# A change to a kernel

A Trainium2 kernel in raw Bass. Each change is traced through the code before it is run; then its result is given, and at the end why.

## The inputs

The reference program's inputs, by name, type and shape:

~~~text
x: float32 [6250, 128]
src: int32 [206250]
dst: int32 [206250]
edge_type_9: int32 [206250]
L0_gnn_W: float32 [128, 128]
L0_gnn_b: float32 [128]
L1_gnn_W_msg: float32 [128, 128]
L1_gnn_b_msg: float32 [128]
L1_gnn_edge_embed: float32 [9, 128]
L1_gnn_W_ih: float32 [384, 128]
L1_gnn_W_hh: float32 [384, 128]
L1_gnn_b_ih: float32 [384]
L1_gnn_b_hh: float32 [384]
~~~

## The kernel

This version passes the check below. Parts that the changes do not touch are left out, as marked.

~~~python
import numpy as np
from contextlib import ExitStack, contextmanager
import concourse.bass as bass
from concourse import mybir
F32, F16, BF16, I32 = mybir.dt.float32, mybir.dt.float16, mybir.dt.bfloat16, mybir.dt.int32
ALU = mybir.AluOpType
ACT = mybir.ActivationFunctionType
AX = mybir.AxisListType.X
N, D, E, TYPES = 6250, 128, 206250, 9
LO = 125
BLOCKS = N // LO
EPS = 1e-5
P = slice(0, LO)
CB = 2
CH = CB * LO
CHUNKS = N // CH
WIN = 2
CHWIN = LO
EDGES_MAX = 128
EDGE = 3 * EDGES_MAX
TA, TB = 3, 3
SLOTS = BLOCKS + TB
WCOLS = WIN * SLOTS
CUTS = (0, 31, 62, 93, CHWIN)
BATCHES = len(CUTS) - 1
BATCH = max(b - a for a, b in zip(CUTS, CUTS[1:]))
QUOTA = 25
# ... lines 28 to 32 left out
RAW = 6
FRING = 6
PARTE = E // LO
HEADS, HLEN = 3125, 66
HPART = HEADS // LO
PAIRS = (CHUNKS + 1) // 2
PNODES = 2 * WIN
REACH = [HLEN + 64 * k for k in range(PNODES)]
# ... lines 41 to 43 left out
STEPS = [(0, 1), (1, 3), (3, 7), (7, 10), (10, PAIRS)]
MAXSTEP = 4
FIRSTHEADS = 13
# ... lines 47 to 52 stand in the diff
XB = BLOCKS // XP
TBATCHES = BLOCKS // TBATCH
# ... lines 55 to 58 left out
SIGNED = [(q, k) for q in range(PAIRS) for k in range(1, PNODES) if PNODES * q + k < BLOCKS]
# ... lines 60 to 75 left out
class Chain:
    def __init__(self, eng, sem):
        self.eng, self.sem, self.base, self.k = eng, sem, 0, 0
    def did(self, ins):
        ins.then_inc(self.sem, 1)
        self.k += 1
        return ins
    def wait(self, but=0):
        self.eng.wait_ge(self.sem, self.base + self.k - but)
    def wait_to(self, k):
        self.eng.wait_ge(self.sem, self.base + k)
    @contextmanager
    def loop(self, i, times, steps):
        before = self.base + self.k
        self.base, self.k = before + steps * i, 0
        yield
        assert self.k == steps, (self.k, steps)
        self.base, self.k = before + steps * times, 0
def over_tiles(eng, body, chain=None, steps=0):
# ... lines 95 to 101 left out
def positive(eng, sem, value):
    if not isinstance(value, int) or value > 0:
        eng.wait_ge(sem, value)
def spread(a, shape):
    return a.unsqueeze(2).broadcast_to(shape)
def gnn(nc, x, edges, dst, dst_heads, w0t, b0, wmt, bm, emb, wiht, whht, bih, bhh, out):
    ctx = ExitStack()
    sems = {name: ctx.enter_context(nc.semaphore(name)) for name in SEMAPHORES}
    def sem(name):
        return sems[name]
# ... lines 112 to 115 left out
    with ctx:
        adj_d = dram("adjacency", (CHUNKS, 128, BLOCKS * CH), F16)
        h1T_d = dram("h1_turned", (CHUNKS, 128, CH), F32)
# ... lines 119 to 121 left out
        x_sb = sb("x_sb", [128, BLOCKS, D], F32)
# ... lines 123 to 128 left out
        HOT = 128 + WCOLS
# ... lines 130 to 132 left out
        combo = hot[:, :, :, 128:HOT]
# ... lines 134 to 136 left out
        fields = sb("fields", [128, FRING, 5, EDGES_MAX], F16)
# ... lines 138 to 141 left out
        iota_w = sb("iota_w", [128, WCOLS], F16)
        iota_lo = sb("iota_lo", [128, 128], F16)
        iota_row = sb("iota_row", [128, LO + 1], F16)
        iota_t = sb("iota_t", [128, 1 + WIN, TB], F16)
        ident = sb("ident", [128, 128], F32)
        identh = sb("identh", [128, 128], F16)
        nidenth = sb("nidenth", [128, 128], F16)
        ones = sb("ones", [128, 128], F32)
        onesh = sb("onesh", [128, 1], F16)
        iota_s = sb("iota_s", [128, PAIRS + 1], F16)
        onesb = sb("onesb", [128, LO], BF16)
        b_parts = sb("b_parts", [128, CB, D], BF16)
# ... lines 154 to 185 left out
        least = sb("least", [128, 1], F32)
# ... lines 187 to 191 left out
        aggr = sb("aggr", [128, CH], F32)
        hst = sb("hst", [128, CH], F32)
# ... lines 194 to 222 left out
        tri, at = carve(early, at, 128)
# ... lines 224 to 226 left out
        raw_dst, at = carve(early.bitcast(I32), 0, PARTE + 1)
        unsorted = early[:, at:at + PARTE // 2].bitcast(F16)
        at += PARTE // 2
        h0 = tabs[1][:, :].bitcast(F32).rearrange("p (b f) -> p b f", f=D)
        rz, at = carve(early, at, 2, CH)
        msgs, at = carve(early, at, CH)
        nin, at = carve(early, at, CH)
# ... lines 234 to 239 stand in the diff
        counted_v = counted_n.rearrange("p (h n) -> p h n", n=CH)
        ps = ctx.enter_context(nc.psum_tensor("ps", [128, 8, 512], F32))
# ... lines 242 to 246 left out
        psRZ = [ps[:, 3 * a, 0:CH] for a in range(2)]
        psN = ps[:, 1, :].rearrange("p (a n) -> p a n", a=2)[:, :, 0:CH]
        psO = ps[P, 2, 0:CB * D].rearrange("p (b f) -> p b f", f=D)
# ... lines 250 to 255 left out
        out_v = out.rearrange("(p b) f -> p b f", p=LO)
# ... lines 257 to 264 left out
        rows_in, erows_in, diag, same, lower, sums, before = (cut(k, 128) for k in range(7))
# ... lines 266 to 295 left out
        def blocks(q):
            return slice(CB * q, CB * q + CB)
# ... lines 298 to 301 left out
        def chunk(m):
            return (CHUNKS - 2, CHUNKS - 1)[m] if m < 2 else m - 2
# ... lines 304 to 311 left out
        def sync_prepare(sp):
            sp.dma_start(heads_i[:, :], dst_heads).then_inc(sem("heads_in"), 16)
            for to, a in ((wm_sb[:, :], wmt), (bm_sb[:, :], bm.partition_broadcast(128)), (embs[:, :], emb),
                          (b0_sb[:, :], b0.partition_broadcast(128)), (bg_i[:, :], bih), (bg_h[:, :], bhh)):
                sp.dma_start(to, a).then_inc(sem("weights_in"), 16)
            sp.wait_ge(sem("ends_set"), 1)
# ... lines 318 to 325 left out
            sp.dma_start(w0_sb[:, :], w0t).then_inc(sem("later_in"), 16)
        def sync_build(sp):
            for c in range(CHUNKS):
                if c >= 2:
                    sp.wait_ge(sem("hst"), c - 1)
                    sp.dma_start(h1T_d[c - 2], hst[:, :]).then_inc(sem("h1T_out"), 16)
                sp.wait_ge(sem("evac"), UNITS * (c + 1))
                par = c % 2
                if c < CHUNKS - 2:
# ... lines 335 to 337 left out
                    sp.dma_start(adj_d[c, LO:128, 0:first], ring[LO:128, par, BLOCKS * CH:SLOTS * CH])\
                      .then_inc(sem(f"adj_out{par}"), 16)
# ... lines 340 to 369 stand in the diff
                q, s = chunk(m), slot(m)
                for j, (a, b) in enumerate(PARTS):
                    sp.wait_ge(sem("used1"), 4 * (m - 2) + j + 1)
# ... lines 373 to 410 stand in the diff
            gp.iota(iota_row[:, :], [[1, LO + 1]], base=KEY, channel_multiplier=0, allow_small_or_imprecise_dtypes=True)
            gp.iota(iota_w[:, :].rearrange("p (d n) -> p d n", d=WIN), [[BLOCKS, WIN], [1, SLOTS]], base=0,
                    channel_multiplier=0, allow_small_or_imprecise_dtypes=True)
            gp.iota(iota_t[:, 0, :], [[1, TA]], base=KEY, channel_multiplier=0, allow_small_or_imprecise_dtypes=True)
            gp.iota(iota_t[:, 1:1 + WIN, :], [[TB, WIN], [1, TB]], base=0, channel_multiplier=0,
                    allow_small_or_imprecise_dtypes=True).then_inc(sem("consts"), 1)
# ... lines 417 to 422 left out
            def run_edges(g):
                gp.wait_ge(sem("run_i"), step_of(g) + 1)
                positive(gp, sem("fields"), g - RAW + 1)
                gp.indirect_dma_start(raw[P, g % RAW, :], None, edges.rearrange("(a n) k -> a (n k)", a=1),
                                      bass.IndirectOffsetOnAxis(run_i[P, g:g + 1], 1)).then_inc(sem(f"runs_in{g % RAW}"), 16)
# ... lines 428 to 437 left out
        def search_heads(v, ch):
# ... lines 439 to 459 left out
            v.tensor_copy(totals[P, :], psCnt[:, PAIRS:PAIRS + 1].broadcast_to([LO, PAIRS])).then_inc(sem("totals"), 1)
            v.wait_ge(sem("counted"), 1)
            ch.did(v.tensor_scalar(row[P, :], psCnt[:, 0:PAIRS], -1.0, 0.0, ALU.add, ALU.max))
            ch.wait()
# ... lines 464 to 470 stand in the diff
            for j in range(JUNK):
                positive(v, sem(f"signs{j}"), len(range(j, signed, JUNK)))
        def search_runs(v, ch, m):
            a, b = STEPS[m]
            n, whole = b - a, min(b, BLOCKS // PNODES)
            v.wait_ge(sem(f"cand_in{m}"), 16 * n)
            ch.did(v.tensor_tensor(below[P, 0:n, :], cand[P, a:b, 0:HLEN], spread(thr[P, a:b], [LO, n, HLEN]), ALU.is_lt))
            ch.wait()
            ch.did(v.tensor_reduce(cnt[P, 0:n], below[P, 0:n, :], AX, ALU.add))
            ch.wait()
            firsts = starts[P, PNODES * a:BLOCKS:PNODES][:, 0:n]
            ch.did(v.tensor_tensor(firsts, row[P, a:b], cnt[P, 0:n], ALU.add))
            signed_waits(v, *max((q, k) for q, k in SIGNED if q < b))
            others = starts[P, PNODES * a:PNODES * whole].rearrange("p (q k) -> p q k", k=PNODES)[:, :, 1:PNODES]
            ch.did(v.scalar_tensor_tensor(others, node_sums[P, a:whole, :], 0.5, row_half[P, a:whole, :], ALU.mult, ALU.add))
            if whole < b:
                ch.did(v.scalar_tensor_tensor(starts[P, PNODES * whole + 1:BLOCKS].unsqueeze(1),
                                              node_sums[P, whole:b, 0:BLOCKS - PNODES * whole - 1], 0.5,
                                              row_half[P, whole:b, 0:BLOCKS - PNODES * whole - 1], ALU.mult, ALU.add))
            ch.wait()
            runs = slice(2 * a, min(2 * b, CHUNKS))
            v.tensor_scalar(run_i[P, runs], starts[P, 0:BLOCKS:WIN][:, runs], 3.0, None, ALU.mult).then_inc(sem("run_i"), 1)
        def unpack_steps(v, ch, g, n):
            at, to = slice(g % RAW, g % RAW + n), slice(g % FRING, g % FRING + n)
# ... lines 495 to 517 left out
            v.scalar_tensor_tensor(f_col, t_n, float(BLOCKS), e_src, ALU.mult, ALU.add).then_inc(sem("fields"), n)
# ... lines 519 to 521 left out
                pass
        def vector_prepare(v, ch):
# ... lines 524 to 535 stand in the diff
            ch.did(v.tensor_copy(b_parts[0:1, 0, :], b0_sb[0:1, :]))
            ch.did(v.tensor_copy(bias_high.bitcast(BF16)[:, 0:D], b0_sb[:, :]))
# ... lines 538 to 556 left out
        def row_stats(v, ch, k, a, b):
            v.wait_ge(sem(f"x_in{k}"), 32)
            for n in range(k * XB + a, k * XB + b):
                ch.did(v.bn_stats(xst[P, n, :], x_sb[P, n, :]))
        def join_stats(v, ch):
# ... lines 562 to 565 left out
            ch.wait(but=1)
            ch.did(v.scalar_tensor_tensor(xdif[P, :], xdif[P, :], D / 4.0, xdif[P, :], ALU.mult, ALU.mult))
            ch.did(v.tensor_scalar(nmean[P, :], xsum[P, :], -0.5, None, ALU.mult))
            ch.wait(but=1)
# ... lines 570 to 589 left out
        def check_sorted(v, ch):
            v.wait_ge(sem("dst_in"), 16)
            ch.did(v.tensor_tensor(unsorted[P, :], raw_dst[P, 1:PARTE + 1], raw_dst[P, 0:PARTE], ALU.is_lt))
            ch.wait()
            ch.did(v.tensor_reduce(flags[P, 1:2], unsorted[P, :], AX, ALU.max))
        def scale_rows(v, ch):
# ... lines 596 to 598 left out
            v.scalar_tensor_tensor(a0[P, :], deg[P, :], 1.0, a0[P, :], ALU.max, ALU.mult).then_inc(sem("a_square"), 1)
# ... lines 600 to 607 left out
            v.tensor_tensor(c0[P, :], nmean[P, :], a0[P, :], ALU.mult).then_inc(sem("scale0"), 1)
# ... lines 609 to 613 left out
        def low_rows(v, t):
            at = slice(TBATCH * t, TBATCH * t + TBATCH)
            v.wait_ge(sem("tab0_hi"), t + 1)
            v.scalar_tensor_tensor(tabv[0][P, at, 1, :], h0[P, at, :], 0.0, tabv[0][P, at, 0, :], ALU.max,
                                   ALU.subtract).then_inc(sem("tab0"), 1)
        def onehots(v, ch, c, b):
# ... lines 620 to 625 left out
            else:
                positive(v, sem("spent"), (BATCHES - 1) * before + k + 1)
            n = CUTS[b + 1] - CUTS[b]
            at = slice(CUTS[b], CUTS[b + 1])
            lo2, col2 = (mch[:, par, k, at, :] for k in range(2))
            even = LO + 1
            ch.did(v.tensor_tensor(
                lohot[:, s, 0:n, 0:even].rearrange("p k (a t) -> p k a t", t=2),
# ... lines 634 to 647 stand in the diff
                            iota_t[:, :, :].unsqueeze(1).broadcast_to([128, n, 1 + WIN, TB]),
                            mch_s[:, par, :, at, :].rearrange("p m k t -> p k m t"),
                            ALU.is_equal).then_inc(sem("onehot"), 1)
        def post0_x_vector(v, ch, k):
            v.wait_ge(sem("psX"), k + 1)
            v.tensor_tensor(x_sb[P, blocks(k), :], psX, x_sb[P, blocks(k), :], ALU.add).then_inc(sem("x1"), 1)
# ... lines 654 to 660 left out
        def post0_norm_vector(v, ch, k):
# ... lines 662 to 664 left out
            v.scalar_tensor_tensor(pnm[P, :], pmv[P, :, 0], -1.0, prs[P, :], ALU.mult, ALU.mult).then_inc(sem("pnm"), 1)
        def vector_build(v, ch):
            for c in range(CHUNKS):
# ... lines 668 to 670 left out
                for b in range(BATCHES):
                    onehots(v, ch, c, b)
                    if c >= 2 and (BATCHES * (c - 2) + b) % AHEAD == 0:
# ... lines 674 to 679 stand in the diff
                            search_runs(v, ch, 2)
                            unpack(v, ch, 1, 2)
                        if b == 2:
                            row_stats(v, ch, 4, 0, XB)
                            join_stats(v, ch)
                            search_runs(v, ch, 3)
                        if b == 3:
                            search_runs(v, ch, 4)
                            scale_rows(v, ch)
# ... lines 689 to 704 stand in the diff
        def add_counts(v, m, j):
            a, b = (CH * k for k in PARTS[j])
# ... lines 707 to 716 left out
        def post1_gate_vector(v, ch, m):
            v.wait_ge(sem("psN"), m + 1)
            v.wait_ge(sem("r"), m + 1)
            positive(v, sem("nn"), m)
            ch.did(v.scalar_tensor_tensor(nin, psN[:, 1, :], bg_h[:, 2:3], rz[:, 0, :], ALU.add, ALU.mult))
            ch.wait()
            v.tensor_tensor(nin, nin, psN[:, 0, :], ALU.add).then_inc(sem("nin"), 1)
        def post1_state_vector(v, ch, m):
            v.wait_ge(sem("z"), m + 1)
            v.wait_ge(sem("nn"), m + 1)
            positive(v, sem("psO"), m)
            ch.did(v.tensor_tensor(hnew, h1c[:, m % 2, :], nn, ALU.subtract))
            ch.wait()
# ... lines 730 to 735 stand in the diff
            v.tensor_tensor(x_sb[P, blocks(q), :], psO, x_sb[P, blocks(q), :], ALU.add).then_inc(sem("result"), 1)
        def fold_counts(v, ch, to, other):
            ch.did(v.tensor_tensor(counted_v[P, :, 0:to], counted_v[P, :, 0:to], counted_v[P, :, other:other + to],
# ... lines 739 to 750 left out
        def vector_layer1(v, ch):
            last = CHUNKS - 1
            v.wait_ge(sem("built"), UNITS * CHUNKS)
            add_counts(v, 0, 0)
            post0_x_vector(v, ch, last)
# ... lines 756 to 762 stand in the diff
                parts = [divmod(i, 4) for i in range(counted, to)]
                counted = to
                add_counts(v, *parts[0])
                add_counts(v, *parts[1])
                post1_gate_vector(v, ch, m - 1)
                add_counts(v, *parts[2])
# ... lines 769 to 774 stand in the diff
            fold_counts(v, ch, 124, 126)
            fold_counts(v, ch, 62, 64)
            post1_gate_vector(v, ch, last - 1)
            fold_counts(v, ch, 32, 32)
            post1_state_vector(v, ch, last - 1)
            compare_degrees(v, ch)
            post1_out_vector(v, last - 1)
# ... lines 782 to 788 stand in the diff
            for k in range(1, PNODES):
                if (q, k) not in SIGNED:
                    continue
                made, j = divmod(SIGNED.index((q, k)), JUNK)
                positive(act, sem(f"signs{j}"), made)
                act.activation(signs[P, j, 0:REACH[k]], cand[P, q, 0:REACH[k]], ACT.Sign, bias=thr_sign[P, q, k:k + 1],
                               scale=-2.0, accum_out=node_sums[P, q, k - 1:k]).then_inc(sem(f"signs{j}"), 1)
        def row_keys(act, g, n):
            at, to = slice(g % RAW, g % RAW + n), slice(g % FRING, g % FRING + n)
# ... lines 798 to 802 left out
        def turn_scalar_steps(act, g):
            par = g % 2
            act.wait_ge(sem("turned"), g + 1)
            positive(act, sem("onehot"), BATCHES * (g - 1))
# ... lines 807 to 809 left out
            act.activation(mch[:, par, 1, :, :], spread(psTurn[:, 1, :], [128, CHWIN, 2]), ACT.Copy,
                           bias=-float(place * WIN * BLOCKS)).then_inc(sem("mch_keys"), 1)
# ... lines 812 to 824 left out
        def evacuate(act, c, u):
# ... lines 826 to 829 left out
            to = lambda k, banks, m: adj[c % 2][:, :, k:k + banks * m].rearrange("p h (b x) -> p h b x", b=banks)
# ... lines 831 to 852 left out
        def post0_aggr_scalar(act, k):
            act.wait_ge(sem("used0"), k + 1)
            positive(act, sem("psX"), k)
            act.activation(by_block(aggr[:, :]), by_node(psD[k % 2]), ACT.Relu, scale=1.0 / HSCALE)\
               .then_inc(sem("aggr"), 1)
# ... lines 858 to 867 left out
        def post0_h1_half(act, k, j):
            ins = act.activation(h1s[P, j, :], x_sb[P, CB * k + j, :], ACT.Relu, bias=pnm[P, j:j + 1],
                                 scale=prs[P, j:j + 1])
            if j == CB - 1:
                ins.then_inc(sem("h1"), 1)
# ... lines 873 to 879 stand in the diff
            if k == 0:
                act.wait_ge(sem("tab0"), BLOCKS // TBATCH)
            act.activation(tabv[1][P, blocks(k), 0, :], psM, ACT.Copy).then_inc(sem("tab_hi"), 1)
        def post0_low_scalar(act, k):
            act.wait_ge(sem("psF"), k + 1)
            act.activation(tabv[1][P, blocks(k), 1, :], psM, ACT.Copy).then_inc(sem("tab_lo"), 1)
# ... lines 886 to 895 left out
        def scalar_main(act):
# ... lines 897 to 906 stand in the diff
            turn_scalar(act, 0)
            search_signs(act, 3)
# ... lines 909 to 952 left out
        def post1_message_scalar(act, m):
            act.wait_ge(sem("used1"), 4 * m + 4)
            positive(act, sem("psZ"), m)
            act.activation(by_block(msgs), by_node(psD[(CHUNKS + m) % 2]), ACT.Copy, scale=ginv[:, 0:1])\
               .then_inc(sem("msg"), 1)
        def post1_gate_scalar(act, m):
            act.wait_ge(sem("psR"), m + 1)
            positive(act, sem("hnew"), m)
            act.activation(rz[:, 0, :], psRZ[0], ACT.Sigmoid, bias=bg[:, 0:1]).then_inc(sem("r"), 1)
            act.wait_ge(sem("psZ"), m + 1)
            act.activation(rz[:, 1, :], psRZ[1], ACT.Sigmoid, bias=bg[:, 1:2]).then_inc(sem("z"), 1)
            act.wait_ge(sem("nin"), m + 1)
            act.activation(nn, nin, ACT.Tanh, bias=bg_i[:, 2:3]).then_inc(sem("nn"), 1)
        def scalar_layer1(act):
            post0_scalar(act, CHUNKS - 1)
# ... lines 968 to 981 stand in the diff
            pe.wait_ge(sem("squares"), 1)
# ... lines 983 to 988 stand in the diff
            positive(pe, sem("mch"), g)
            for k, f in enumerate((F_LO, F_COL, F_TA)):
                pe.matmul(psTurn[:, k, :], fields[P, g % FRING, f, :], identh[P, P], start=True, stop=True)
            pe.matmul(psTurn[:, 3, :], fields[P, g % FRING, F_NODE, :], ident3[P, P], start=True, stop=False)
            pe.matmul(psTurn[:, 3, :], fields[P, g % FRING, F_TA, :], nident3[P, P], start=False, stop=False)
            pe.matmul(psTurn[:, 3, :], fields[P, g % FRING, F_TYPE, :], identh[P, P], start=False, stop=True)\
              .then_inc(sem("turned"), 1)
        def build_window(pe, c, w):
# ... lines 997 to 999 left out
            if k == 0:
                pe.wait_ge(sem("onehot"), BATCHES * c + b + 1)
# ... lines 1002 to 1010 left out
        def product0(pe, c, first, last):
            for i in range(first, last):
                h, s = divmod(i, 2)
                mm = pe.matmul(psD[c % 2], tabv[0][P, h, s, :], adj[c % 2][P, h, :], start=i == 0,
                               stop=i == 2 * BLOCKS - 1)
                if i == 2 * BLOCKS - 1:
                    mm.then_inc(sem("used0"), 1)
        def post0_x_tensor(pe, k):
            pe.wait_ge(sem("aggr"), k + 1)
            positive(pe, sem("tab_lo"), k)
            if k == 0:
                pe.wait_ge(sem("later_in"), 16)
# ... lines 1023 to 1033 left out
        def post0_table_tensor(pe, k):
            pe.wait_ge(sem("hst"), k + 1)
# ... lines 1036 to 1044 left out
        SENT = [0, 14, 38, 60, 80, 100]
        def tensor_build(pe):
            for c in range(CHUNKS):
                sent = 0
                for w in range(CHWIN):
                    build_window(pe, c, w)
                    if c == 0 and w == CUTS[2]:
                        pe.wait_ge(sem("gsc_set"), 1)
                        pe.matmul(psG, gsc[0:1, :], ones[0:1, 0:1], start=True, stop=True).then_inc(sem("g_col"), 1)
                    if c == 0 and w == 3 * QUOTA:
                        turn_tensor(pe, 1)
# ... lines 1056 to 1065 stand in the diff
                            positive(pe, sem("aggr"), c - 2)
                        b, k = divmod(w, QUOTA)
                        to = (SENT[1] * (k - 11) // (QUOTA - 12) if b == 0 else
                              SENT[b] + (SENT[b + 1] - SENT[b]) * (k + 1) // QUOTA)
                        product0(pe, c - 1, sent, to)
                        sent = to
# ... lines 1072 to 1078 stand in the diff
            pe.wait_ge(sem("aggr"), CHUNKS - 2)
            steps = (post0_x_tensor, post0_turn_tensor, post0_table_tensor, post0_low_tensor)
            for a, b, post in zip((0, 16, 50, 60, 70), (16, 50, 60, 70, 100), steps + (None,)):
# ... lines 1082 to 1104 stand in the diff
            for j in range(CB):
                last = pe.transpose(psO[:, j, :], hnew[:, LO * j:LO * (j + 1)], ident[:, :])
            last.then_inc(sem("psO"), 1)
        LAST0 = {8: post0_x_tensor, 26: post0_turn_tensor, 31: post0_table_tensor, 36: post0_low_tensor}
        def tensor_layer1(pe):
# ... lines 1110 to 1112 left out
            for m in range(CHUNKS):
                bank = (CHUNKS + m) % 2
                if m:
                    positive(pe, sem("msg"), m - 1)
                else:
                    pe.wait_ge(sem("aggr"), CHUNKS - 1)
                for j, (a, b) in enumerate(PARTS):
                    if m >= 2:
                        pe.wait_ge(sem(f"load{slot(m)}_{j}"), 16 * (m // 2))
                    for h in range(a, b):
# ... lines 1123 to 1129 left out
                            last.then_inc(sem("used1"), 1)
                        if m == 0 and h in LAST0:
# ... lines 1132 to 1140 stand in the diff
        def general_sync(sp):
            sp.dma_start(flat_e[P, :], edges[0:E, :].rearrange("(p n) k -> p (n k)", p=LO)).then_inc(sem("Gflat_in"), 16)
            sp.dma_start(x_sb[P, :, :], x_v).then_inc(sem("Gx_in"), 16)
            sp.wait_ge(sem("Gtab_zero"), 1)
            zero = tabs[0][:, :].bitcast(F32)[P, 0:(N + LO) // LO * D // 3]
            for k in range(2):
                rows = sum_d[k].rearrange("(p r) f -> p (r f)", p=LO)
# ... lines 1148 to 1153 left out
            def sums_in(L, n):
                positive(sp, sem(f"Gturned{L}"), n)
                sp.dma_start(sum_in[P, :, :], sum_v[L][:, blocks(n), :]).then_inc(sem(f"Gsum_in{L}"), 16)
            sp.wait_ge(sem("Gadded0"), 16 * PARTE)
            for n in range(CHUNKS):
                sums_in(0, n)
                sp.wait_ge(sem("Gtbs"), n + 1)
                sp.dma_start(table_v[:, blocks(n), :], Gtbs[P, :, :]).then_inc(sem("Gtable1_out"), 16)
            sp.wait_ge(sem("Gadded1"), 16 * PARTE)
            for n in range(CHUNKS):
                sums_in(1, n)
                sp.wait_ge(sem("Gresult"), n + 1)
                sp.dma_start(out_v[:, blocks(n), :], x_sb[P, blocks(n), :]).then_inc(sem("Gout"), 16)
# ... lines 1167 to 1203 left out
        def general_gpsimd(gp):
# ... lines 1205 to 1208 left out
            gp.affine_select(out=before[:, :], in_=before[:, :], compare_op=ALU.is_gt, fill=0.0, base=0,
                             pattern=[[-1, 128]], channel_multiplier=1)
            gp.iota(trash_c, [[1, 1]], base=N, channel_multiplier=1,
                    allow_small_or_imprecise_dtypes=True).then_inc(sem("Gconst"), 1)
            gp.wait_ge(sem("Gsum_zero"), 96)
            gp.wait_ge(sem("Gemb_out"), 16)
            for L in range(2):
# ... lines 1216 to 1219 left out
                def tile(t):
                    gp.wait_ge(sem("Gindex"), t + 1 + PARTE * L)
                    gp.sem_inc(sem("Gconst"), 1)
                    gp.indirect_dma_start(rows_in[0:NE, :], None, table_d,
                                          bass.IndirectOffsetOnAxis(isrc[0:NE, :], 0)).then_inc(sem(f"Grows{L}"), 16)
                    if L:
                        gp.indirect_dma_start(erows_in[0:NE, :], None, emb_d,
                                              bass.IndirectOffsetOnAxis(itype[0:NE, :], 0)).then_inc(sem("Gerows"), 16)
                    gp.wait_ge(sem("Gsums"), t + 1 + PARTE * L)
# ... lines 1229 to 1302 left out
        def general_post0_vector(v, ch, n):
# ... lines 1304 to 1322 left out
            v.scalar_tensor_tensor(pnm[P, :], pmv[P, :, 0], -0.5, prs[P, :], ALU.mult, ALU.mult).then_inc(sem("Gpnm"), 1)
# ... lines 1324 to 1327 left out
        def general_post1_vector(v, ch, n):
# ... lines 1329 to 1343 left out
            v.tensor_tensor(x_sb[P, blocks(n), :], GpsM, x_sb[P, blocks(n), :], ALU.add).then_inc(sem("Gresult"), 1)
        def general_tensor(pe):
# ... lines 1346 to 1355 left out
            for L in range(2):
                def tile(t):
                    pe.wait_ge(sem("Gdiag"), t + 1 + PARTE * L)
                    pe.matmul(GpsA[0:NE, 0:NE], ones[0:NE, 0:NE], diag[0:NE, 0:NE], start=True, stop=True)\
                      .then_inc(sem("Gacross"), 1)
                    pe.wait_ge(sem("Gsame"), t + 1 + PARTE * L)
# ... lines 1362 to 1395 left out
        def general_post1_tensor(pe, n):
# ... lines 1397 to 1407 left out
            pe.matmul(GpsN[:, 1, :], whh_sb[:, w], h, start=True, stop=True).then_inc(sem("GpsN"), 1)
            pe.wait_ge(sem("Ghnew"), n + 1)
            positive(pe, sem("Gresult"), n)
            for j in range(CB):
                last = pe.transpose(GpsM[:, j, :], Ghnew[:, LO * j:LO * (j + 1)], ident[:, :])
            last.then_inc(sem("GpsO"), 1)
        block = ctx.enter_context(nc.Block())
        def branch(eng, general):
# ... lines 1416 to 1422 stand in the diff
            sync_prepare(sp)
# ... lines 1424 to 1430 stand in the diff
            scalar_layer1(act)
# ... lines 1432 to 1438 left out
            ch = Chain(v, sem("v_chain"))
# ... lines 1440 to 1470 left out
~~~

## The check

Each version is built for the chip and then run in the instruction-level simulator with its race detector on. The run must end, and the outputs must be finite and agree with the reference within bounds. A version can fail by a data race, a semaphore race, a deadlock, NaN or inf, wrong values, a read of memory that it has not written, or a refusal by the build. The simulator fills memory that was never written with NaN and refuses most reads of bytes that still belong to an earlier tile.

## Change 1, to the kernel above

~~~diff
--- before.py
+++ after.py
@@ -47,6 +47,7 @@
 MAGIC = 12582912.0
 KEY = 1025
 HSCALE = 4096.0
+ORDER_AT = 2
 PARTS = [(0, 13), (13, 26), (26, 38), (38, BLOCKS)]
 TBATCH = 10
 XP = 5
@@ -234,6 +235,7 @@
         nn, at = carve(early, at, CH)
         hnew, at = carve(early, at, CH)
         h1c, at = carve(early, at, 2, CH)
+        old_part, new_share = hst[:, :], aggr[:, :]
         words = raw[:, :, :].rearrange("p g n -> p (g n)").bitcast(F32)
         wih_sb, whh_sb = words[:, 0:3 * D], words[:, 3 * D:6 * D]
         counted_n = work[:, 0:BLOCKS * CH // 2].bitcast(F16)
@@ -340,30 +342,31 @@
                 else:
                     sp.dma_start(ring[LO:128, par, 0:TB * CH], ring[LO:128, par, BLOCKS * CH:SLOTS * CH])\
                       .then_inc(sem("types_moved"), 16)
+                if c == CHUNKS - 2:
+                    sp.wait_ge(sem("fields"), CHUNKS)
+                    for to, a in ((wih_sb, wiht), (whh_sb, whht)):
+                        sp.dma_start(to, a).then_inc(sem("later_in"), 16)
             sp.wait_ge(sem("scaled"), 1)
             for k in range(TA):
                 sp.dma_start(tabv[1][LO + k:LO + k + 1, 0:TB, :, :], embh[TB * k:TB * (k + 1), :, :])\
                   .then_inc(sem("emb_in"), 16)
-            for k in range(CHUNKS - 2, CHUNKS):
-                sp.wait_ge(sem("hst"), k + 1)
-                sp.dma_start(h1T_d[k], hst[:, :]).then_inc(sem("h1T_out"), 16)
+            sp.wait_ge(sem("used0"), CHUNKS)
+            for m in range(2):
+                sp.wait_ge(sem("hst"), chunk(m) + 1)
+                sp.dma_start(h1c[:, m, :], hst[:, :]).then_inc(sem(f"h1c_in{m}"), 16)
         def sync_h1(sp, m):
-            sp.wait_ge(sem("h1T_out"), 16 * CHUNKS)
+            sp.wait_ge(sem("h1T_out"), 16 * (CHUNKS - 2))
             positive(sp, sem("hnew"), m - 1)
             sp.dma_start(h1c[:, m % 2, :], h1T_d[chunk(m)]).then_inc(sem(f"h1c_in{m % 2}"), 16)
         def sync_result(sp, m):
             sp.wait_ge(sem("result"), m + 1)
             q = chunk(m)
             sp.dma_start(out_v[:, blocks(q), :], x_sb[P, blocks(q), :]).then_inc(sem("out"), 16)
+        def last_result(eng, rows):
+            eng.wait_ge(sem("result"), CHUNKS)
+            q = chunk(CHUNKS - 1)
+            eng.dma_start(out_v[rows, blocks(q), :], x_sb[rows, blocks(q), :]).then_inc(sem("out"), 16)
         def sync_layer1(sp):
-            sp.wait_ge(sem("fields"), CHUNKS)
-            for to, a in ((wih_sb, wiht), (whh_sb, whht)):
-                sp.dma_start(to, a).then_inc(sem("later_in"), 16)
-            sp.wait_ge(sem("used0"), CHUNKS)
-            halo = bass.AP(tensor=dst.tensor, offset=dst.offset, ap=[[PARTE, LO], [1, PARTE + 1]])
-            sp.dma_start(raw_dst[P, :], halo).then_inc(sem("dst_in"), 16)
-            sync_h1(sp, 0)
-            sync_h1(sp, 1)
             sp.wait_ge(sem("adj_out0"), 48 * 12)
             sp.wait_ge(sem("adj_out1"), 48 * 11)
             for m in range(2, CHUNKS):
@@ -373,38 +376,41 @@
                     sp.wait_ge(sem("added"), 4 * (m - 2) + j + 1)
                     sp.dma_start(ring[:, s, a * CH:b * CH], adj_d[q, :, a * CH:b * CH]).then_inc(sem(f"load{s}_{j}"), 16)
                 sync_h1(sp, m)
+                if m == ORDER_AT:
+                    halo = bass.AP(tensor=dst.tensor, offset=dst.offset, ap=[[PARTE, LO], [1, PARTE + 1]])
+                    sp.dma_start(raw_dst[P, :], halo).then_inc(sem("dst_in"), 16)
                 if m >= 4:
                     sync_result(sp, m - 4)
-            for m in range(CHUNKS - 4, CHUNKS):
+            for m in range(CHUNKS - 4, CHUNKS - 1):
                 sync_result(sp, m)
             sp.wait_ge(sem("emb_in"), 16 * TA)
+            last_result(sp, slice(0, 112))
         def gpsimd_main(gp):
-            gp.iota(iota_lo[:, :], [[1, 128]], base=0, channel_multiplier=0, allow_small_or_imprecise_dtypes=True)
-            gp.iota(iota_s[:, :], [[PNODES, PAIRS + 1]], base=0, channel_multiplier=0, allow_small_or_imprecise_dtypes=True)\
+            gp.iota(iota_s[:, :], [[PNODES, PAIRS + 1]], base=0, channel_multiplier=0, allow_small_or_imprecise_dtypes=True)
+            gp.iota(iota_lo[:, :], [[1, 128]], base=0, channel_multiplier=0, allow_small_or_imprecise_dtypes=True)\
               .then_inc(sem("iotas"), 1)
-            gp.memset(ones[:, :], 1.0)
             gp.memset(tri, 1.0)
-            gp.memset(ident[:, :], 0.0).then_inc(sem("consts0"), 1)
+            gp.memset(ident[:, :], 0.0)
+            gp.memset(ones[:, :], 1.0).then_inc(sem("consts0"), 1)
+            gp.wait_ge(sem("consts0"), 1)
+            gp.affine_select(out=tri, in_=tri, compare_op=ALU.is_gt, fill=0.0, base=0,
+                             pattern=[[1, 128]], channel_multiplier=-1).then_inc(sem("consts0"), 1)
+            gp.affine_select(out=ident[:, :], in_=ident[:, :], compare_op=ALU.not_equal, fill=1.0, base=0,
+                             pattern=[[-1, 128]], channel_multiplier=1).then_inc(sem("consts0"), 1)
             gp.iota(thr[:, :], [[PNODES, PAIRS]], base=0, channel_multiplier=BLOCKS, allow_small_or_imprecise_dtypes=True)
             gp.iota(thr_sign[:, :, :].rearrange("p q k -> p (q k)"), [[2, PAIRS * PNODES]], base=-1,
                     channel_multiplier=2 * BLOCKS, allow_small_or_imprecise_dtypes=True)
             gp.iota(half, [[0, PAIRS], [32, PNODES - 1]], base=REACH[1] // 2, channel_multiplier=0,
                     allow_small_or_imprecise_dtypes=True)
             gp.memset(node_sums, -1024.0)
+            gp.memset(least[:, :], 2e-35)
             gp.memset(starts[:, BLOCKS:BLOCKS + 1], float(E)).then_inc(sem("ends_set"), 1)
-            gp.wait_ge(sem("consts0"), 1)
-            gp.affine_select(out=tri, in_=tri, compare_op=ALU.is_gt, fill=0.0, base=0,
-                             pattern=[[1, 128]], channel_multiplier=-1)
-            gp.affine_select(out=ident[:, :], in_=ident[:, :], compare_op=ALU.not_equal, fill=1.0, base=0,
-                             pattern=[[-1, 128]], channel_multiplier=1).then_inc(sem("consts0"), 1)
-            gp.wait_ge(sem("consts0"), 2)
+            gp.wait_ge(sem("consts0"), 3)
             gp.tensor_scalar(nidenth[:, :], ident[:, :], -1.0, None, ALU.mult)
             gp.tensor_copy(identh[:, :], ident[:, :])
             gp.tensor_scalar(ident3[:, :], ident[:, :], float(TB), None, ALU.mult)
             gp.tensor_scalar(nident3[:, :], ident[:, :], -float(TB), None, ALU.mult)
             gp.iota(beyond[:, :], [[WIN, AHEAD]], base=KEY + WIN, channel_multiplier=0, allow_small_or_imprecise_dtypes=True)
-            gp.memset(onesb[:, :], 1.0)
-            gp.memset(least[:, :], 2e-35)
             gp.memset(b_parts[:, :, :], 0.0)
             gp.iota(thr_key[:, :], [[WIN, CHUNKS]], base=-KEY, channel_multiplier=BLOCKS,
                     allow_small_or_imprecise_dtypes=True)
@@ -464,7 +470,7 @@
             ch.did(v.tensor_scalar(row[P, :], row[P, :], float(HLEN), None, ALU.mult))
             ch.wait()
             v.tensor_copy(row_i[P, :], row[P, :]).then_inc(sem("rows_i"), 1)
-            v.wait_ge(sem("consts"), 1)
+            v.wait_ge(sem("ends_set"), 1)
             ch.did(v.tensor_tensor(row_half[P, :, :], half[P, :, :], spread(row[P, :], [LO, PAIRS, PNODES - 1]), ALU.add))
         def signed_waits(v, q, k):
             signed = SIGNED.index((q, k)) + 1
@@ -524,12 +530,10 @@
             v.memset(epst[:, :], EPS)
             search_heads(v, ch)
             weight_squares(v, ch)
+            search_runs(v, ch, 0)
             split_bias(v, ch)
+            row_stats(v, ch, 0, 0, XB)
             v.wait_ge(sem("consts"), 1)
-            search_runs(v, ch, 0)
-            row_stats(v, ch, 0, 0, XB)
-            search_runs(v, ch, 1)
-            row_stats(v, ch, 1, 0, XB)
             unpack(v, ch, 0, 1)
             scale_weights(v, ch)
         def split_bias(v, ch):
@@ -634,14 +638,11 @@
                 iota_row[:, 0:even].rearrange("p (n t) -> p n t", t=2).unsqueeze(1)
                     .broadcast_to([128, n, even // 2, 2]),
                 lo2.unsqueeze(2).broadcast_to([128, n, even // 2, 2]), ALU.is_equal))
-            for d in range(WIN):
-                cols = slice(SLOTS * d, SLOTS * d + BLOCKS)
-                ch.did(v.tensor_tensor(
-                    combo[:, s, 0:n, cols].rearrange("p k (a t) -> p k a t", t=2),
-                    iota_w[:, cols].rearrange("p (n t) -> p n t", t=2).unsqueeze(1)
-                        .broadcast_to([128, n, BLOCKS // 2, 2]),
-                    col2.unsqueeze(2).broadcast_to([128, n, BLOCKS // 2, 2]), ALU.is_equal))
-            ch.wait(but=WIN)
+            blocks_of = lambda a: a.rearrange("p k (d h) -> p k d h", d=WIN)[:, :, :, 0:BLOCKS]
+            ch.did(v.tensor_tensor(blocks_of(combo[:, s, 0:n, :]),
+                                   blocks_of(iota_w[:, :].unsqueeze(1).broadcast_to([128, n, WCOLS])),
+                                   col2.unsqueeze(2).broadcast_to([128, n, BLOCKS, 2]), ALU.is_equal))
+            ch.wait(but=1)
             if b == 0:
                 v.wait_ge(sem("mch"), c + 1)
             v.tensor_tensor(typehot[:, s, 0:n, :, :],
@@ -674,6 +675,8 @@
                         next(steps, None)
                     if c == 0:
                         if b == 0:
+                            row_stats(v, ch, 1, 0, XB)
+                            search_runs(v, ch, 1)
                             row_stats(v, ch, 2, 0, XB)
                         if b == 1:
                             row_stats(v, ch, 3, 0, XB)
@@ -689,16 +692,18 @@
                     if c == 1:
                         if b < TBATCHES - ON_ACT:
                             rows_vector(v, ch, ON_ACT + b)
-                        if b:
+                        if 1 <= b <= 2:
                             low_rows(v, b - 1)
+                        if b == 2:
+                            low_rows(v, 2)
                     if c >= 2 and b == 2:
                         post0_x_vector(v, ch, c - 2)
                     if c >= 2 and b == BATCHES - 1:
                         post0_norm_vector(v, ch, c - 2)
                 if c == 1:
+                    for t in range(3, TBATCHES):
+                        low_rows(v, t)
                     unpack(v, ch, AHEAD, AHEAD)
-                    for t in range(BATCHES - 1, TBATCHES):
-                        low_rows(v, t)
             scale_embedding(v, ch)
             post0_x_vector(v, ch, CHUNKS - 2)
             post0_norm_vector(v, ch, CHUNKS - 2)
@@ -730,6 +735,16 @@
             ch.did(v.tensor_tensor(hnew, rz[:, 1, :], hnew, ALU.mult))
             ch.wait()
             v.tensor_tensor(hnew, nn, hnew, ALU.add).then_inc(sem("hnew"), 1)
+        def last_state_vector(v, ch, m):
+            v.wait_ge(sem("z"), m + 1)
+            positive(v, sem("psO"), m)
+            ch.did(v.tensor_tensor(old_part, rz[:, 1, :], h1c[:, m % 2, :], ALU.mult))
+            ch.did(v.tensor_scalar(new_share, rz[:, 1, :], -1.0, 1.0, ALU.mult, ALU.add))
+            ch.wait()
+            v.wait_ge(sem("nn"), m + 1)
+            ch.did(v.tensor_tensor(hnew, new_share, nn, ALU.mult))
+            ch.wait()
+            v.tensor_tensor(hnew, old_part, hnew, ALU.add).then_inc(sem("hnew"), 1)
         def post1_out_vector(v, m):
             q = chunk(m)
             v.wait_ge(sem("psO"), m + 1)
@@ -756,7 +771,6 @@
             post0_norm_vector(v, ch, last)
             for j in range(1, 4):
                 add_counts(v, 0, j)
-            check_sorted(v, ch)
             counted = 4
             for m in range(1, last):
                 to = 4 * (m + 1) + max(0, m + 5 - last)
@@ -769,6 +783,8 @@
                 post1_state_vector(v, ch, m - 1)
                 add_counts(v, *parts[3])
                 post1_out_vector(v, m - 1)
+                if m == ORDER_AT + 1:
+                    check_sorted(v, ch)
                 for part in parts[4:]:
                     add_counts(v, *part)
             v.wait_ge(sem("added"), 4 * CHUNKS)
@@ -782,7 +798,7 @@
             post1_gate_vector(v, ch, last)
             v.wait_ge(sem("flag_sum"), 1)
             v.tensor_scalar(flag_i[:, :], psFlag, 0.0, None, ALU.is_gt).then_inc(sem("flag_set"), 1)
-            post1_state_vector(v, ch, last)
+            last_state_vector(v, ch, last)
             post1_out_vector(v, last)
         def search_signs(act, q):
             act.wait_ge(sem(f"cand_in{step_of(2 * q)}"), 16 * (STEPS[step_of(2 * q)][1] - STEPS[step_of(2 * q)][0]))
@@ -873,7 +889,9 @@
         def post0_hst_scalar(act, k):
             act.wait_ge(sem("psT"), k + 1)
             positive(act, sem("psM"), k)
-            positive(act, sem("h1T_out"), 16 * k)
+            positive(act, sem("h1T_out"), 16 * min(k, CHUNKS - 2))
+            if k == CHUNKS - 1:
+                act.wait_ge(sem("h1c_in0"), 16)
             act.activation(hst[:, :], psT, ACT.Copy).then_inc(sem("hst"), 1)
         def post0_high_scalar(act, k):
             act.wait_ge(sem("psM"), k + 1)
@@ -897,10 +915,12 @@
             act.wait_ge(sem("heads_in"), 16)
             load_x(act, 0)
             load_x(act, 1)
+            act.wait_ge(sem("consts0"), 1)
+            act.activation(onesb[:, :], ones[:, 0:LO], ACT.Sign)
+            act.wait_ge(sem("ends_set"), 1)
+            search_signs(act, 0)
             act.wait_ge(sem("sq_sum"), 1)
-            act.wait_ge(sem("consts"), 1)
             act.activation(gsc[:, :], psB, ACT.Sqrt, bias=least[:, :]).then_inc(sem("wm_norm"), 1)
-            search_signs(act, 0)
             search_signs(act, 1)
             search_signs(act, 2)
             row_keys(act, 0, 1)
@@ -968,14 +988,15 @@
             for m in range(CHUNKS):
                 post1_message_scalar(act, m)
                 post1_gate_scalar(act, m)
+            last_result(act, slice(112, LO))
         def tensor_prepare(pe):
-            pe.wait_ge(sem("consts"), 1)
             for j in range(HPART):
                 if j in (0, FIRSTHEADS):
                     pe.wait_ge(sem("headhots"), 1 if j == 0 else 2)
                 last = pe.matmul(psCnt, headhot[P, j, 0:LO], below_head[P, j, :], start=j == 0, stop=False,
                                  skip_group_check=True)
             last.then_inc(sem("hist"), 1)
+            pe.wait_ge(sem("consts0"), 3)
             pe.wait_ge(sem("totals"), 1)
             pe.matmul(psCnt[:, 0:PAIRS], tri[P, P], totals[P, :], start=False, stop=True, skip_group_check=True)\
               .then_inc(sem("counted"), 1)
@@ -983,6 +1004,7 @@
             pe.matmul(psB, ones[:, :], sq[:, 0, :], start=True, stop=False)
             pe.matmul(psB, ones[0:TYPES, :], sq[0:TYPES, 1, :], start=False, stop=False)
             pe.matmul(psB, ones[0:1, :], sq[0:1, 2, :], start=False, stop=True).then_inc(sem("sq_sum"), 1)
+            pe.wait_ge(sem("consts"), 1)
             turn_tensor(pe, 0)
         def turn_tensor(pe, g):
             pe.wait_ge(sem("fields"), g + 1)
@@ -1056,10 +1078,10 @@
                     if c and w == UNIT and c + 1 < CHUNKS:
                         turn_tensor(pe, c + 1)
                     if c == 1 and w in (CUTS[2] - 1, CUTS[3] - 1):
-                        t = 0 if w < CUTS[2] else 1
                         pe.wait_ge(sem("evac"), UNITS)
-                        pe.wait_ge(sem("tab0"), t + 1)
-                        product0(pe, 0, 2 * TBATCH * t, 2 * TBATCH * (t + 1))
+                        for t in ((0,) if w < CUTS[2] else (1, 2)):
+                            pe.wait_ge(sem("tab0"), t + 1)
+                            product0(pe, 0, 2 * TBATCH * t, 2 * TBATCH * (t + 1))
                     if c >= 2 and w >= 12:
                         if w == 12:
                             pe.wait_ge(sem("evac"), UNITS * c)
@@ -1072,7 +1094,7 @@
                     if c >= 2 and w in POST0:
                         POST0[w](pe, c - 2)
                 if c == 1:
-                    for t in range(2, TBATCHES):
+                    for t in range(3, TBATCHES):
                         pe.wait_ge(sem("tab0"), t + 1)
                         product0(pe, 0, 2 * TBATCH * t, 2 * TBATCH * (t + 1))
             pe.wait_ge(sem("evac"), UNITS * CHUNKS)
@@ -1082,23 +1104,35 @@
                 product0(pe, CHUNKS - 1, a, b)
                 if post:
                     post(pe, CHUNKS - 2)
-        def post1_gates_tensor(pe, m):
-            pe.wait_ge(sem("msg"), m + 1)
+        def post1_gates_waits(pe, m):
             positive(pe, sem("z"), m)
             positive(pe, sem("nin"), m)
             if m == 0:
                 pe.wait_ge(sem("later_in"), 48)
             pe.wait_ge(sem(f"h1c_in{m % 2}"), 16 * (m // 2 + 1))
+        def gate_weights(w, a):
+            return w[:, D * a:D * (a + 1)]
+        def post1_gates_tensor(pe, m):
+            pe.wait_ge(sem("msg"), m + 1)
+            post1_gates_waits(pe, m)
             h = h1c[:, m % 2, :]
-            def gate(a):
-                w = slice(D * a, D * (a + 1))
-                pe.matmul(psRZ[a], wih_sb[:, w], msgs, start=True, stop=False)
-                return pe.matmul(psRZ[a], whh_sb[:, w], h, start=False, stop=True)
-            gate(0).then_inc(sem("psR"), 1)
-            w = slice(2 * D, 3 * D)
-            pe.matmul(psN[:, 0, :], wih_sb[:, w], msgs, start=True, stop=True)
-            pe.matmul(psN[:, 1, :], whh_sb[:, w], h, start=True, stop=True).then_inc(sem("psN"), 1)
-            gate(1).then_inc(sem("psZ"), 1)
+            pe.matmul(psRZ[0], gate_weights(wih_sb, 0), msgs, start=True, stop=False)
+            pe.matmul(psRZ[0], gate_weights(whh_sb, 0), h, start=False, stop=True).then_inc(sem("psR"), 1)
+            pe.matmul(psN[:, 0, :], gate_weights(wih_sb, 2), msgs, start=True, stop=True)
+            pe.matmul(psN[:, 1, :], gate_weights(whh_sb, 2), h, start=True, stop=True).then_inc(sem("psN"), 1)
+            pe.matmul(psRZ[1], gate_weights(wih_sb, 1), msgs, start=True, stop=False)
+            pe.matmul(psRZ[1], gate_weights(whh_sb, 1), h, start=False, stop=True).then_inc(sem("psZ"), 1)
+        def last_gates_old_tensor(pe, m):
+            post1_gates_waits(pe, m)
+            h = h1c[:, m % 2, :]
+            pe.matmul(psRZ[0], gate_weights(whh_sb, 0), h, start=True, stop=False)
+            pe.matmul(psN[:, 1, :], gate_weights(whh_sb, 2), h, start=True, stop=True)
+            pe.matmul(psRZ[1], gate_weights(whh_sb, 1), h, start=True, stop=False)
+        def last_gates_new_tensor(pe, m):
+            pe.wait_ge(sem("msg"), m + 1)
+            pe.matmul(psRZ[0], gate_weights(wih_sb, 0), msgs, start=False, stop=True).then_inc(sem("psR"), 1)
+            pe.matmul(psN[:, 0, :], gate_weights(wih_sb, 2), msgs, start=True, stop=True).then_inc(sem("psN"), 1)
+            pe.matmul(psRZ[1], gate_weights(wih_sb, 1), msgs, start=False, stop=True).then_inc(sem("psZ"), 1)
         def post1_turn_tensor(pe, m):
             pe.wait_ge(sem("hnew"), m + 1)
             positive(pe, sem("result"), m)
@@ -1132,9 +1166,11 @@
                             LAST0[h](pe, CHUNKS - 1)
                     if m and j == 1:
                         post1_gates_tensor(pe, m - 1)
+                    if m == CHUNKS - 1 and j == 2:
+                        last_gates_old_tensor(pe, m)
                     if m and j == 3:
                         post1_turn_tensor(pe, m - 1)
-            post1_gates_tensor(pe, CHUNKS - 1)
+            last_gates_new_tensor(pe, CHUNKS - 1)
             pe.wait_ge(sem("mismatch"), 1)
             pe.matmul(psFlag, over[P, 0:1], ones[P, 0:1], start=True, stop=True).then_inc(sem("flag_sum"), 1)
             post1_turn_tensor(pe, CHUNKS - 1)
@@ -1416,7 +1452,7 @@
             eng.wait_ge(sem("flag_set"), 1)
             flag = eng.value_load(flag_i[0:1, 0:1], min_val=0, max_val=1)
             with eng.If(flag == 1):
-                eng.wait_ge(sem("out"), 16 * CHUNKS)
+                eng.wait_ge(sem("out"), 16 * (CHUNKS + 1))
                 general(eng)
         @block.sync
         def _(sp):
@@ -1424,7 +1460,7 @@
             sync_build(sp)
             sync_layer1(sp)
             branch(sp, general_sync)
-            sp.wait_ge(sem("out"), 16 * CHUNKS)
+            sp.wait_ge(sem("out"), 16 * (CHUNKS + 1))
         @block.scalar
         def _(act):
             scalar_main(act)
~~~

### Trace

**Step 1. Hunks in order.**
- `ORDER_AT = 2`; the names `old_part` (hst) and `new_share` (aggr) are added.
- sync_build: `wih_sb`/`whh_sb` loads move to c == 23. The h1 of chunks 23 and 24 goes hst → `h1c[:, m, :]` instead of through DRAM.
- sync_layer1: the halo load moves to m == 2. The last result is split into rows 0:112 (SP) and 112:125 (act).
- gpsimd_main: order changes, `consts0` reaches 3, the `onesb` memset goes, and `least` moves before `ends_set`.
- Vector: `row_half` waits `ends_set`; prepare is reordered; search_runs(1) and row_stats(1) move to c = 0, b = 0; two combo compares become one; low_rows is rescheduled; `last_state_vector` is new; check_sorted moves to m == 3.
- Scalar: hst waits change, `onesb` is made by Sign, waits change, last_result is added.
- PE: waits move, product0 batches shift, the last gates split into old and new halves.
- `out` total becomes 16 * 26.

**Step 2. Weights at c == 23.** Could the SP stall the build on `fields` 25? SP has passed `evac` for chunk 23, and PE called `turn_tensor(pe, 24)` at w == UNIT of c = 23, which needs fields 25. The value is already there. `later_in`: w0 gives 16; the PE wait for 16 at k = 0 happens by c = 2, long before the two new increments, ordered through evac. The gates wait 48, the full sum. No mixed count.

**Step 3. hst to h1c.** chunk(0) = 23, chunk(1) = 24. SP waits used0 25, then hst 24, and copies hst to h1c[0]. Act for k = 24 waits h1T_out 16*23 (DRAM stores are chunks 0..22, which is 23) and `h1c_in0` 16, so hst is not overwritten early. Then hst 25, copy to h1c[1].
Is there a cycle? used0 25 is produced by PE at the end of tensor_build, whose last portion (70..100) needs no chunk-24 post. hst 25 comes from LAST0 during m = 0. No cycle.
Counts: h1c_in0 gets m = 0, 2, ..., 24 = 13 increments, and the last wait is 16*(12+1). h1c_in1 gets 12, and m = 23 waits 16*12. Matches.
The first h1c write now precedes the hst write of chunk 24. Whether any chunk-24 scratch shares those bytes of `early` lies in omitted lines.

**Step 4. Halo.** SP issues it at m = 2 after `sync_h1(sp, 2)`, which waits hnew 1, made by the vector at m = 1. Vector check_sorted is at m = 3, after the adds of m = 3, whose loads SP issues at m = 3 behind the halo, needing used1 8 and added 8. All are reachable. raw_dst lies at offset 0 of early, below `unsorted`, rz and the rest.

**Step 5. Result split.** SP issues m = 0..23 and its part; act issues the other: 24 + 2 = 26 increments. Both final waits ask 16*26. Rows 112..124 complete LO = 125. Act's wait on result 25 follows its last gate, so nothing upstream needs act.

**Step 6. gpsimd constants.** `consts0` is 1 after tri, ident and ones memsets; the affine_selects wait for it. The total of 3 is met by two further increments. PE waits 3 before tri and ones are read. Act reads ones after 1. `half`, `thr`, `thr_sign`, `node_sums` and `least` all stand before the `ends_set` increment, so the new waits cover row_half, Sign and Sqrt. The onesb write by act precedes its later aggr increments, which PE waits on in post0_x. Sign(1) = 1.

**Step 7. b_parts.** gpsimd does `gp.memset(b_parts[:, :, :], 0.0)` after ends_set and before consts. The vector writes `b_parts[0:1, 0, :]` in split_bias, now ahead of `v.wait_ge(sem("consts"), 1)`. Before the change the consts wait inside search_heads covered it. Does anything else order the two? `search_runs(v, ch, 0)` now runs first and waits `cand_in0`. Candidate rows are chosen by `row_i`, an indirect load, which the Trainium skill assigns to GpSimd (DMA page, issuing engine by pattern). If issued in the omitted lines right after consts, the gather is later in Pool's queue than the memset. But the same skill's GPSIMD page says a Pool instruction's completion is not a barrier for the next, so this ordering is weaker than the consts wait. The issue lines are left out. This stays the most exposed pair; physically the memset ends long before the gather lands.

**Step 8. Combo compare.** Output is [128, n, 2, 50], in0 the same, in1 [128, n, 50, 2] from col2 [128, n, 2]. Three free dims each, 100n elements each. Does the swapped order give wrong values? Each key is written twice by `spread(..., [128, CHWIN, 2])`, so all 100 elements per window are the same key. iota_w holds 50d + h, so results equal the old ones. Whether the builder compares shapes rather than counts is not shown. `ch.wait(but=1)` leaves only this compare outstanding; the lohot op is waited as before.

**Step 9. Vector prepare and c = 0.** unpack(0,1) needs group 0, step 0: available. onehots(0,0) needs act's turn_scalar(0), behind signs 0..2, which need only cand. search_runs(1) then gives groups 2..5 before unpack(1,2) at b = 1. row_stats(1) still precedes join_stats at b = 2.

**Step 10. low_rows and product0.** Vector order is t = 0 (b 1), 1 and 2 (b 2), 3 and 4 (end of c = 1). PE takes t = 0 at w 61, t = 1, 2 at w 92, t = 3, 4 after the loop: 0..20..60..100, each once. At w 92 PE waits tab0 3, which follows onehots(1,2) and tab0_hi 3. The act schedule for tab0_hi is omitted; the vector side has no need of PE windows after 92. unpack(3,3) now comes later, but PE's turn 2 needs only fields 3, already given.

**Step 11. Last gates.** At m = 24, j = 2, PE waits z 24, nin 24, h1c_in0. nin 24 comes from post1_gate_vector(23), needing psN 24 from j == 1 of the same m, and `added` 100, reached at vector m = 23 (96 + 4). No cycle. Banks: psRZ in 0 and 3, psN in 1, psO in 2. The old half starts banks 0 and 3; the new half adds with start=False. In bank 1, the start of psN[:,0,:] clears bits, not the finished data of half 1. The turn of m = 23 writes bank 2 only.

**Step 12. last_state_vector.** hst's last reader is the DMA to h1c[1], awaited by PE through h1c_in1, then psZ and z reach the vector. aggr's last reader is PE's post0_x(24), ordered likewise. Algebra: z*h + (1-z)*n equals n + z*(h-n). hnew is protected by psO 24, and the chain waits stand between dependent ops.

**Step 13. Weighing.** No printed line yields a certain fault. Ranked risks: the b_parts write-after-write (race), the operand shape order in the combo compare (refusal), and an unseen tab0_hi schedule (deadlock). The riskiest new access is `b_parts[0:1, 0, :]`, closed, as far as can be seen, by `v.wait_ge(sem(f"cand_in{m}"), 16 * n)`. The forecast leans to a pass.

Verdict before the run: it passes the check (chance of passing: 64 in 100).

### Result

The version failed with a data race.

~~~text
RaceCondition: Single-core race (core 0)
WRITE(b_parts) without proper synchronization with prior op WRITE(b_parts) which is Pool instruction #24, but this WRITE is only synchronized with Pool instructions through #18.
Prior Instruction I-3356 :  PL Memset out=[dt.bfloat16@b_parts_set:[[256, 128], [1, 256]]] mode=Const constant=0 
Current Instruction I-3752 : DVE TensorCopy out=[dt.bfloat16@b_parts_set:[[256, 1], [1, 128]]] in=[dt.float32@b0_sb_set:[[128, 1], [1, 128]]]  update:S[v_chain]++1
~~~

## Trying a fix

Step 7 found it: the `b_parts` memset is Pool #24, and `ends_set`, six instructions earlier, covers DVE only through #18; `cand_in0` adds nothing. The memset must precede that increment. ScalarE's `row_keys` lost its `consts` wait likewise; it returns there.

~~~diff
--- before.py
+++ after.py
@@ -405,4 +405,5 @@
             gp.memset(node_sums, -1024.0)
             gp.memset(least[:, :], 2e-35)
+            gp.memset(b_parts[:, :, :], 0.0)
             gp.memset(starts[:, BLOCKS:BLOCKS + 1], float(E)).then_inc(sem("ends_set"), 1)
             gp.wait_ge(sem("consts0"), 3)
@@ -412,5 +413,4 @@
             gp.tensor_scalar(nident3[:, :], ident[:, :], -float(TB), None, ALU.mult)
             gp.iota(beyond[:, :], [[WIN, AHEAD]], base=KEY + WIN, channel_multiplier=0, allow_small_or_imprecise_dtypes=True)
-            gp.memset(b_parts[:, :, :], 0.0)
             gp.iota(thr_key[:, :], [[WIN, CHUNKS]], base=-KEY, channel_multiplier=BLOCKS,
                     allow_small_or_imprecise_dtypes=True)
@@ -924,4 +924,5 @@
             search_signs(act, 1)
             search_signs(act, 2)
+            act.wait_ge(sem("consts"), 1)
             row_keys(act, 0, 1)
             turn_scalar(act, 0)
~~~

The memset now completes under the `ends_set` increment that the vector waits for before `split_bias`, so the reported pair is ordered. The ScalarE wait asks for a single Pool increment that depends on nothing ScalarE does later, so no cycle or count changes. What remains is a fault hidden behind this one: scratch shared in left-out lines, or the new hst and aggr writes. Chance of passing: 77 in 100.

The patched version passed the check.

The run confirms that the `b_parts` memset placed before the `ends_set` increment cures the race and exposes no second fault; the patched version was not run on a chip. `ends_set` now also waits for that memset. The ScalarE `consts` wait guessed at a `thr_key` read in left-out lines. It was not tested alone and may be more order than needed. A `consts` wait ahead of `split_bias` would also order the pair.

## Why change 1 failed

The rule comes from the code and the message: a wait covers Pool only up to the instruction that increments. Before the change `v.wait_ge(sem("consts"), 1)` stood ahead of `row_half`, and so ahead of `split_bias`. The Trainium skill's overview calls unsynchronised access by two engines a real hazard. If the memset landed last, the bias part would be zero; how often a chip would show this was not run.

The trace in hindsight. Step 7 went wrong. It found the exact pair and the lost wait, then took the wait on `cand_in` in `search_runs` as the order between them. It supposed that Pool issues the candidate gather after the memset and that the gather's completion implies the memset's.

The first half was a guess at left-out lines, and step 7 itself called the second weak. "Physically the memset ends long before the gather lands" is timing, not an order. No printed line orders the pair.

Step 13 repeated the error by naming that wait as the closing line. The other two risks it ranked, the operand shapes of the combo compare and the `tab0_hi` schedule, stand unchanged in the patched version, which passed, so the check found neither to be a fault. Step 9 said that signs 0..2 need only `cand`; they also read `thr_sign`, which the new `ends_set` wait covers.

To carry over. When a wait is replaced by one on an earlier increment of the same engine, list every read and write of that engine between the two increments, and find what still orders each before the other engine's conflicting accesses. A DMA wait that merely takes long does not order them.
